# A change to a kernel

A Trainium2 kernel in Tile. Each change is traced through the code before it is run; then its result is given, and at the end why.

## The inputs

From the reference program:

~~~python
kernel_name = 'mk_gnn_preln_d1_gnn_r8_e6f850'
def setup_inputs(seed: int=0):
    np.random.seed(seed)
    _w = jnp.asarray
    def _rec_inputs():
        import jax
        import jax.numpy as jnp
        _gk = jax.random.key(seed)
        x = -0.000202 + 1 * jax.random.normal(jax.random.fold_in(_gk, 1), (12500, 128), jnp.float32)
        _s = jax.random.randint(jax.random.fold_in(_gk, 2), (200000,), 0, 12500, jnp.int32)
        _d = jax.random.randint(jax.random.fold_in(_gk, 3), (200000,), 0, 12500, jnp.int32)
        _loop = jnp.arange(12500, dtype=jnp.int32)
        src = jnp.concatenate([_s, _d, _loop])
        dst = jnp.concatenate([_d, _s, _loop])
        _o = jnp.argsort(dst, stable=True)
        src = src[_o]
        dst = dst[_o]
        edge_attr_20 = -8.62073e-06 + 0.999901 * jax.random.normal(jax.random.fold_in(_gk, 12), (412500, 20), jnp.float32)
        edge_weight = jax.random.uniform(jax.random.fold_in(_gk, 13), (412500,), jnp.float32, 0.0, 0.999999)
        return (x, src, dst, edge_attr_20, edge_weight)
    x, src, dst, edge_attr_20, edge_weight = _rec_inputs()
    def _L0_gnn_setup():
        import jax, jax.numpy as jnp
        import numpy as np
        N_ATOMS = 6250
        N_EDGES = 200000
        N_ATOM_BASIS = 128
        N_RBF = 20
        N_FILTERS = 128
        LOG2 = 0.6931471805599453
        def ssp(x):
            return jax.nn.softplus(x) - LOG2
        key = jax.random.key(seed)
        ks = jax.random.split(key, 16)
        x = jax.random.normal(ks[0], (N_ATOMS, N_ATOM_BASIS), dtype=jnp.float32)
        f_ij = jax.random.normal(ks[1], (N_EDGES, N_RBF), dtype=jnp.float32)
        rcut_ij = jax.random.uniform(ks[2], (N_EDGES,), dtype=jnp.float32)
        idx_i = jnp.sort(jax.random.randint(ks[3], (N_EDGES,), 0, N_ATOMS))
        idx_j = jax.random.randint(ks[4], (N_EDGES,), 0, N_ATOMS)
        s = lambda fi: 1.0 / np.sqrt(fi)
        W_in2f = jax.random.normal(ks[5], (N_ATOM_BASIS, N_FILTERS), dtype=jnp.float32) * s(N_ATOM_BASIS)
        W_f1 = jax.random.normal(ks[6], (N_RBF, N_FILTERS), dtype=jnp.float32) * s(N_RBF)
        b_f1 = jnp.zeros((N_FILTERS,), dtype=jnp.float32)
        W_f2 = jax.random.normal(ks[7], (N_FILTERS, N_FILTERS), dtype=jnp.float32) * s(N_FILTERS)
        b_f2 = jnp.zeros((N_FILTERS,), dtype=jnp.float32)
        W_o1 = jax.random.normal(ks[8], (N_FILTERS, N_ATOM_BASIS), dtype=jnp.float32) * s(N_FILTERS)
        b_o1 = jnp.zeros((N_ATOM_BASIS,), dtype=jnp.float32)
        W_o2 = jax.random.normal(ks[9], (N_ATOM_BASIS, N_ATOM_BASIS), dtype=jnp.float32) * s(N_ATOM_BASIS)
        b_o2 = jnp.zeros((N_ATOM_BASIS,), dtype=jnp.float32)
        return {'x': x, 'f_ij': f_ij, 'rcut_ij': rcut_ij, 'idx_i': idx_i, 'idx_j': idx_j, 'W_in2f': W_in2f, 'W_f1': W_f1, 'b_f1': b_f1, 'W_f2': W_f2, 'b_f2': b_f2, 'W_o1': W_o1, 'b_o1': b_o1, 'W_o2': W_o2, 'b_o2': b_o2}
    _L0_gnn_all = _L0_gnn_setup()
    _L0_gnn_in = {k: v for k, v in _L0_gnn_all.items() if k in ('W_in2f', 'W_f1', 'b_f1', 'W_f2', 'b_f2', 'W_o1', 'b_o1', 'W_o2', 'b_o2')}
    del _L0_gnn_all
    return {'x': x, 'src': src, 'dst': dst, 'edge_attr_20': edge_attr_20, 'edge_weight': edge_weight, 'L0_gnn_W_in2f': _L0_gnn_in['W_in2f'], 'L0_gnn_W_f1': _L0_gnn_in['W_f1'], 'L0_gnn_b_f1': _L0_gnn_in['b_f1'], 'L0_gnn_W_f2': _L0_gnn_in['W_f2'], 'L0_gnn_b_f2': _L0_gnn_in['b_f2'], 'L0_gnn_W_o1': _L0_gnn_in['W_o1'], 'L0_gnn_b_o1': _L0_gnn_in['b_o1'], 'L0_gnn_W_o2': _L0_gnn_in['W_o2'], 'L0_gnn_b_o2': _L0_gnn_in['b_o2']}
~~~

## The kernel

This version passes the check below. Lines that stand in the diff are not repeated here, as marked.

~~~python
from contextlib import ExitStack
# ... lines 2 to 7 stand in the diff
BF16 = mybir.dt.bfloat16
I32 = mybir.dt.int32
AF = mybir.ActivationFunctionType
ALU = mybir.AluOpType
PSUM = bass.MemoryType.PSUM
P = 128
TG = 16
# ... lines 15 to 21 stand in the diff
    return -(-a // b)
@with_exitstack
def gnn_kernel(
    ctx: ExitStack,
    tc: tile.TileContext,
    x: bass.AP,
    src_t: bass.AP,
    dst_t: bass.AP,
    dst_g: bass.AP,
    rcut_t: bass.AP,
    f_t: bass.AP,
    w_in2f: bass.AP,
    w_f1: bass.AP,
    b_f1: bass.AP,
    w_f2: bass.AP,
    b_f2: bass.AP,
    w_o1: bass.AP,
    b_o1: bass.AP,
# ... lines 40 to 45 stand in the diff
    NG, _, RBF, _ = f_t.shape
    NT = NG * TG
    assert D == P and src_t.shape == (P, NT)
    NTILE = ceil_div(N, P)
# ... lines 50 to 55 stand in the diff
    nc.gpsimd.memset(before, 1.0)
    nc.gpsimd.affine_select(out=before, in_=before, compare_op=ALU.is_ge, fill=0.0, base=-1,
                            pattern=[[-1, P]], channel_multiplier=1)
    spare = const.tile([P, 1], F32, name="spare")
    nc.gpsimd.iota(spare, pattern=[[1, 1]], base=N, channel_multiplier=1,
                   allow_small_or_imprecise_dtypes=True)
    half = const.tile([P, 1], F32, name="half")
    nc.vector.memset(half, 0.5)
    eps = const.tile([P, 1], F32, name="eps")
    nc.vector.memset(eps, EPS)
    def load(ap, shape, name):
        t = const.tile(shape, F32, name=name)
        nc.sync.dma_start(t, ap)
        return t
    win = load(w_in2f, [P, P], "win")
    wf2 = load(w_f2, [P, P], "wf2")
    wo1 = load(w_o1, [P, P], "wo1")
    wo2 = load(w_o2, [P, P], "wo2")
    bf1 = load(b_f1[:, None], [P, 1], "bf1")
    bo1 = load(b_o1[:, None], [P, 1], "bo1")
    bf2 = load(b_f2[None, :].to_broadcast([P, P]), [P, P], "bf2")
    bo2 = load(b_o2[None, :].to_broadcast([P, P]), [P, P], "bo2")
    wf1 = const.tile([P, P], F32, name="wf1")
    for j in range(NCHUNK):
        nc.sync.dma_start(wf1[32 * j:32 * j + RBF, :], w_f1)
    def spread(t, n):
        return t[:, None, :].to_broadcast([t.shape[0], n, P])
    prow = const.tile([P, CH], BF16, name="prow")
    nc.gpsimd.iota(prow, pattern=[[0, CH]], base=0, channel_multiplier=1,
# ... lines 85 to 114 stand in the diff
            nc.scalar.dma_start(dg[:n, :], dst_g[g0:g0 + n, :])
            d0 = relp.tile([P, 1], F32, name="d0")
            nc.vector.tensor_copy(d0[:n, :], dg[:n, 0:1])
            rel = relp.tile([P, TG * P], BF16, name="rel")
            nc.vector.tensor_scalar(rel[:n, :], dg[:n, :], d0[:n, :], None, op0=ALU.subtract)
            nc.scalar.dma_start(rel_d[g0:g0 + n, :], rel[:n, :])
# ... lines 121 to 135 stand in the diff
        for c0 in range(0, NTILE, XT):
            n = min(XT, NTILE - c0)
            full = min(n, N // P - c0)
            xb = ln.tile([P, XT, P], F32, name="xb")
            if full < n:
                nc.vector.memset(xb[:, full:n, :], 0.0)
                nc.sync.dma_start(xb[:N % P, full, :], x[(c0 + full) * P:N, :])
            if full:
                nc.sync.dma_start(
                    xb[:, :full, :],
                    x[c0 * P:(c0 + full) * P, :].rearrange("(c p) f -> p c f", p=P),
                )
            st = ln.tile([P, XT, 6], F32, name="st")
            mv = ln.tile([P, XT, 2], F32, name="mv")
            for i in range(n):
                nc.vector.bn_stats(st[:, i, :], xb[:, i, :])
                nc.vector.bn_aggr(mv[:, i, :], st[:, i, :])
            sd = ln.tile([P, XT], F32, name="sd")
            nc.scalar.activation(sd[:, :n], mv[:, :n, 1], AF.Sqrt, bias=eps)
            rs = ln.tile([P, XT], F32, name="rs")
            nc.vector.reciprocal(rs[:, :n], sd[:, :n])
            ve = ln.tile([P, XT], F32, name="ve")
            nc.vector.tensor_scalar(ve[:, :n], mv[:, :n, 1], EPS, -0.5, op0=ALU.add, op1=ALU.mult)
            r2 = ln.tile([P, XT], F32, name="r2")
            nc.vector.tensor_mul(r2[:, :n], rs[:, :n], rs[:, :n])
            nc.vector.tensor_mul(r2[:, :n], r2[:, :n], ve[:, :n])
            nc.vector.scalar_tensor_tensor(rs[:, :n], r2[:, :n], 1.5, rs[:, :n],
                                           op0=ALU.add, op1=ALU.mult)
            hb = ln.tile([P, XT, 3, P], BF16, name="hb")
            for q in range(0, n, QT):
                m = min(QT, n - q)
                xps = ln_ps.tile([P, QT, P], F32, name="xps")
                for i in range(q, q + m):
                    nc.vector.tensor_scalar(xb[:, i, :], xb[:, i, :], mv[:, i, 0:1], rs[:, i:i + 1],
                                            op0=ALU.subtract, op1=ALU.mult)
                    nc.tensor.transpose(xps[:, i - q, :], xb[:, i, :], ident)
                xT = ln.tile([P, QT, P], F32, name="xT")
                nc.scalar.activation(xT[:, :m, :], xps[:, :m, :], AF.Relu)
                hps = ln_ps.tile([P, QT, P], F32, name="hps")
                for i in range(m):
                    nc.tensor.matmul(hps[:, i, :], xT[:, i, :], win, start=True, stop=True)
                nc.scalar.activation(hb[:, q:q + m, 0, :], hps[:, :m, :], AF.Copy)
                left = ln.tile([P, QT, P], F32, name="left")
                nc.vector.tensor_sub(left[:, :m, :], hps[:, :m, :], hb[:, q:q + m, 0, :])
                nc.scalar.activation(hb[:, q:q + m, 1, :], left[:, :m, :], AF.Copy)
                nc.vector.tensor_sub(hb[:, q:q + m, 2, :], left[:, :m, :], hb[:, q:q + m, 1, :])
            nc.sync.dma_start(
                h3[c0 * P:(c0 + n) * P, :].rearrange("(c p) f -> p c f", p=P),
                hb[:, :n, :, :].rearrange("p c k f -> p c (k f)"),
            )
        none = ln.tile([P, 3 * P], BF16, name="none")
        nc.vector.memset(none, 0.0)
        nc.sync.dma_start(h3[NTILE * P:, :], none)
# ... lines 189 to 244 stand in the diff
                nc.sync.dma_start(f[32 * j:32 * j + RBF, :],
                                  f_t[bass.ds(g, 1), j].rearrange("b k n -> k (b n)"))
            ends = []
            for name, t in (("src", src_t), ("dst", dst_t)):
                e = edge.tile([P, TG], I32, name=name)
                nc.sync.dma_start(e, t[:, bass.ds(g * TG, TG)])
                ends.append(e)
            rcut = edge.tile([P, TG], F32, name="rcut")
            nc.sync.dma_start(rcut, rcut_t[:, bass.ds(g * TG, TG)])
            src = edge.tile([P, TG], F32, name="src_f")
            nc.vector.tensor_copy(src, ends[0])
# ... lines 256 to 262 stand in the diff
            softplus_end(a, r)
            count = edge.tile([P, TG], F32, name="count")
            other = edge.tile([P, TG], F32, name="other")
            row = edge.tile([P, TG], I32, name="row")
            for t in range(TG):
                c, i = divmod(t, QT)
                nodes = psum.tile([P, P], F32, name="nodes")
                nc.tensor.transpose(nodes, src[:, t:t + 1].to_broadcast([P, P]), ident)
                same = quad.tile([P, P], F32, name="same")
                nc.vector.tensor_scalar(same, nodes, src[:, t:t + 1], rcut[:, t:t + 1],
                                        op0=ALU.is_equal, op1=ALU.mult)
                mark = quad.tile([P, P], F32, name="mark")
                nc.vector.scalar_tensor_tensor(mark, nodes, src[:, t:t + 1], before,
                                               op0=ALU.is_equal, op1=ALU.mult,
                                               accum_out=count[:, t:t + 1])
                one = slice(t, t + 1)
                nc.vector.tensor_scalar(other[:, one], src[:, one], -1.0, spare,
                                        op0=ALU.mult, op1=ALU.add)
                nc.vector.scalar_tensor_tensor(other[:, one], count[:, one], 0.0, other[:, one],
                                               op0=ALU.is_gt, op1=ALU.mult)
                nc.vector.tensor_add(row[:, one], other[:, one], src[:, one])
                near = quad.tile([P, 3, P], BF16, name="near")
                nc.gpsimd.indirect_dma_start(
                    out=near.rearrange("p k f -> p (k f)"), out_offset=None, in_=h3[:, :],
                    in_offset=bass.IndirectOffsetOnAxis(ap=ends[1][:, one], axis=0))
                v = psum.tile([P, P], F32, name="v")
                nc.tensor.matmul(v, r[:, c, i * P:(i + 1) * P], wf2, start=True, stop=True)
                hg = quad.tile([P, P], F32, name="hg")
                nc.vector.tensor_add(hg, near[:, 1, :], near[:, 2, :])
                nc.vector.tensor_add(hg, hg, near[:, 0, :])
                m = quad.tile([P, P], F32, name="m")
                nc.vector.tensor_add(m, v, bf2)
                nc.vector.tensor_mul(m, m, hg)
                acc = psum.tile([P, P], F32, name="acc")
                nc.tensor.matmul(acc, same, m, start=True, stop=True)
                o = quad.tile([P, P], F32, name="o")
                nc.scalar.activation(o, acc, AF.Copy)
# ... lines 300 to 426 stand in the diff
    import concourse.bacc as bacc
    from concourse.bass_utils import run_bass_kernel_spmd
    x = np.ascontiguousarray(inputs["x"])
    edge_attr = np.asarray(inputs["edge_attr_20"])
# ... lines 431 to 447 stand in the diff
        arrays[name] = np.ascontiguousarray(inputs[f"L0_gnn_{name}"])
    nc = bacc.Bacc("TRN2", target_bir_lowering=False, num_devices=1)
    args = [
        nc.dram_tensor(f"in_{k}", a.shape, mybir.dt.from_np(a.dtype), kind="ExternalInput").ap()
        for k, a in arrays.items()
# ... lines 453 to 458 stand in the diff
~~~

## The check

Each version is built for the chip and then run in the instruction-level simulator with its race detector on. The run must end, and the outputs must be finite and agree with the reference within bounds. A version can fail by a data race, a semaphore race, a deadlock, NaN or inf, wrong values, a read of memory that it has not written, or a refusal by the build. The simulator fills memory that was never written with NaN and refuses most reads of bytes that still belong to an earlier tile. Tile gives a tile its slot at its first write; tiles of one tag take their slots in the order in which the code first writes them, while other ready work may be reordered; a deadlock over slots is found when the kernel is built.

## Change 1, to the kernel above

~~~diff
--- before.py
+++ after.py
@@ -2,6 +2,7 @@
 import concourse.bass as bass
 import concourse.tile as tile
 from concourse import mybir
+from concourse.ap import dram_disjoint_views
 from concourse.masks import make_identity
 from concourse._compat import with_exitstack
 F32 = mybir.dt.float32
@@ -15,7 +16,11 @@
 CH = 512
 NCHUNK = TG * P // CH
 QT = CH // P
-NSUM = 4
+SEGS = (66, 66, 54, 16)
+RW = P + 1
+VIEWS = 16
+ZR = 16
+BIG = float(1 << 20)
 EPS = 1e-5
 XT = 14
 def ceil_div(a, b):
@@ -40,6 +45,7 @@
     w_o2: bass.AP,
     b_o2: bass.AP,
     out: bass.AP,
+    n_edges: int,
 ):
     nc = tc.nc
     N, D = x.shape
@@ -50,6 +56,26 @@
     SUMT = ceil_div(N + P, P)
     parts = next(n for n in range(3, SUMT + 1) if SUMT % n == 0)
     const = ctx.enter_context(tc.tile_pool(name="const", bufs=1))
+    NBLK = NTILE
+    QB = QT * NBLK
+    assert sum(SEGS) == NG
+    NCH = ceil_div(n_edges, CH)
+    class Segment:
+        def __init__(self, k):
+            self.g0 = sum(SEGS[:k])
+            self.c0 = self.g0 * NCHUNK
+            self.c1 = min((self.g0 + SEGS[k]) * NCHUNK, NCH)
+            mean = SEGS[k] * TG * P / QT * P / N
+            spare = QT * TG / 2 * (1 - SEGS[k] / NG)
+            self.cap = ceil_div(mean + spare + 4 * mean ** 0.5, P // QT) * (P // QT)
+            self.cap = int(self.cap)
+            self.T = self.cap * QT // P
+            def low(m):
+                return max(0, int(m - spare / 2 - 5 * m ** 0.5)) // ZR * ZR
+            self.low = low(mean)
+            self.low_last = low(mean * (N % P or P) / P)
+            self.table = tc.dram_tile([QB * self.cap, RW], F32, name=f"slots{k}")
+            self.views = dram_disjoint_views(self.table[:, :], VIEWS)
     ident = const.tile([P, P], F32, name="ident")
     make_identity(nc, ident)
     before = const.tile([P, P], F32, name="before")
@@ -85,30 +111,50 @@
                    allow_small_or_imprecise_dtypes=True)
     ones = const.tile([P, 1], F32, name="ones")
     nc.vector.memset(ones, 1.0)
-    rcut_sb = const.tile([P, NT], F32, name="rcut_sb")
-    nc.scalar.dma_start(rcut_sb, rcut_t)
-    src_f = const.tile([P, NT], F32, name="src_f")
     h3 = tc.dram_tile([(NTILE + 1) * P, 3 * P], BF16, name="h3")
     rel_d = tc.dram_tile([NG, TG * P], BF16, name="rel_d")
     first = const.tile([1, NG], I32, name="first")
     nc.sync.dma_start(first, dst_g[:, 0:1].rearrange("g o -> o g"))
     flag = const.tile([1, 1], I32, name="flag")
-    sums = [tc.dram_tile([SUMT * P, P], F32, name=f"sums{k}") for k in range(NSUM)]
-    with tc.tile_pool(name="prep", bufs=1) as prep:
-        src_i = prep.tile([P, NT], I32, name="src_i")
-        nc.scalar.dma_start(src_i, src_t)
-        nc.vector.tensor_copy(src_f, src_i)
-        zero = prep.tile([P, SUMT // parts * P], F32, name="zero")
-        nc.gpsimd.memset(zero, 0.0)
-        for t in sums:
-            rows = t[:, :].rearrange("(p a c) f -> a p (c f)", p=P, a=parts)
-            for a in range(parts):
-                nc.scalar.dma_start(rows[a], zero)
+    after = const.tile([P, P], BF16, name="after")
+    nc.gpsimd.memset(after, 1.0)
+    nc.gpsimd.affine_select(out=after, in_=after, compare_op=ALU.is_ge, fill=0.0, base=-1,
+                            pattern=[[1, P]], channel_multiplier=-1)
+    nc.vector.scalar_tensor_tensor(after, ident, BIG, after, op0=ALU.mult, op1=ALU.add)
+    less = const.tile([P, P], BF16, name="less")
+    nc.vector.tensor_scalar(less, after, -1.0, None, op0=ALU.mult)
+    ones_b = const.tile([P, P], BF16, name="ones_b")
+    nc.vector.memset(ones_b, 1.0)
+    ones_f = const.tile([P, P], F32, name="ones_f")
+    nc.vector.memset(ones_f, 1.0)
+    blocks = const.tile([P, NBLK], BF16, name="blocks")
+    nc.gpsimd.iota(blocks, pattern=[[1, NBLK]], base=0, channel_multiplier=0,
+                   allow_small_or_imprecise_dtypes=True)
+    places = const.tile([P, P], F32, name="places")
+    nc.gpsimd.iota(places, pattern=[[1, P]], base=0, channel_multiplier=0,
+                   allow_small_or_imprecise_dtypes=True)
+    pcol = const.tile([P, 1], F32, name="pcol")
+    nc.gpsimd.iota(pcol, pattern=[[0, 1]], base=0, channel_multiplier=1,
+                   allow_small_or_imprecise_dtypes=True)
+    bf2_p = const.tile([3, P], BF16, name="bf2_p")
+    left = const.tile([1, P], F32, name="bf2_left")
+    for k in range(3):
+        part = const.tile([1, P], BF16, name=f"bf2_{k}")
+        nc.vector.tensor_copy(part, left if k else bf2[0:1, :])
+        if k < 2:
+            nc.vector.tensor_sub(left, left if k else bf2[0:1, :], part)
+        nc.sync.dma_start(bf2_p[k:k + 1, :], part)
+    zero = const.tile([P, ZR * RW], F32, name="zero")
+    nc.gpsimd.memset(zero, 0.0)
+    bad = const.tile([1, 3 * len(SEGS) + 1], F32, name="bad")
+    nc.vector.memset(bad, 0.0)
+    sums = tc.dram_tile([SUMT * P, P], F32, name="sums")
+    segs = [Segment(k) for k in range(len(SEGS))]
     with tc.tile_pool(name="rel", bufs=2) as relp, tc.tile_pool(
         name="rel_ps", bufs=1, space=PSUM
     ) as rel_ps:
-        bad = relp.tile([P, 4], F32, name="bad", bufs=1)
-        nc.vector.memset(bad, 0.0)
+        out_of = relp.tile([P, 4], F32, name="out_of", bufs=1)
+        nc.vector.memset(out_of, 0.0)
         for k, g0 in enumerate(range(0, NG, P)):
             n = min(P, NG - g0)
             dg = relp.tile([P, TG * P], I32, name="dg")
@@ -121,15 +167,15 @@
             ends = relp.tile([P, 2], F32, name="ends")
             nc.vector.tensor_reduce(ends[:n, 0:1], rel[:n, :], axis=mybir.AxisListType.X, op=ALU.max)
             nc.vector.tensor_reduce(ends[:n, 1:2], rel[:n, :], axis=mybir.AxisListType.X, op=ALU.min)
-            nc.vector.tensor_scalar(bad[:n, 2 * k:2 * k + 1], ends[:n, 0:1], float(P), None,
+            nc.vector.tensor_scalar(out_of[:n, 2 * k:2 * k + 1], ends[:n, 0:1], float(P), None,
                                     op0=ALU.is_ge)
-            nc.vector.tensor_scalar(bad[:n, 2 * k + 1:2 * k + 2], ends[:n, 1:2], 0.0, None,
+            nc.vector.tensor_scalar(out_of[:n, 2 * k + 1:2 * k + 2], ends[:n, 1:2], 0.0, None,
                                     op0=ALU.is_lt)
         worst = relp.tile([P, 1], F32, name="worst", bufs=1)
-        nc.vector.tensor_reduce(worst, bad, axis=mybir.AxisListType.X, op=ALU.max)
+        nc.vector.tensor_reduce(worst, out_of, axis=mybir.AxisListType.X, op=ALU.max)
         nbad = rel_ps.tile([1, 1], F32, name="nbad")
         nc.tensor.matmul(nbad, worst, ones, start=True, stop=True)
-        nc.vector.tensor_copy(flag, nbad)
+        nc.vector.tensor_copy(bad[:, 3 * len(SEGS):], nbad)
     with tc.tile_pool(name="ln", bufs=2) as ln, tc.tile_pool(
         name="ln_ps", bufs=2, space=PSUM
     ) as ln_ps:
@@ -189,56 +235,45 @@
     tc.keep_in_program_order(nc.scalar.preload_act_table_set("natural_log_exp_and_others"))
     def softplus_parts(a, r, z, bias):
         nc.scalar.activation(a, z, AF.Abs, bias=bias)
-        nc.vector.tensor_scalar(r, z, bias, 0.0, op0=ALU.add, op1=ALU.max)
+        nc.scalar.activation(r, z, AF.Relu, bias=bias)
     def softplus_end(a, r):
         nc.scalar.activation(a, a, AF.Exp, scale=-1.0)
         nc.scalar.activation(a, a, AF.Ln, bias=half, scale=0.5)
         nc.vector.tensor_add(r, r, a)
-    def finish(sums, edge, quad, psum):
-        for t0 in range(0, NTILE, QT):
-            n = min(QT, NTILE - t0)
-            n0 = t0 * P
-            full = min(n, N // P - t0)
-            rest = N - n0 - full * P if full < n else 0
-            s = edge.tile([P, len(sums), QT, P], F32, name="s_out", tag="s_out")
-            for k, table in enumerate(sums):
-                nc.sync.dma_start(s[:, k, :n, :],
-                                  table[n0:n0 + n * P, :].rearrange("(c p) f -> p c f", p=P))
-            xo = quad.tile([P, QT, P], F32, name="xo")
-            pieces = []
-            if full:
-                pieces.append((P, slice(0, full), slice(n0, n0 + full * P)))
-            if rest:
-                pieces.append((rest, slice(full, n), slice(n0 + full * P, N)))
-            for p, cs, rows in pieces:
-                nc.scalar.dma_start(xo[:p, cs, :], x[rows, :].rearrange("(c p) f -> p c f", p=p))
-            for k in range(1, len(sums)):
-                nc.vector.tensor_add(s[:, 0, :n, :], s[:, 0, :n, :], s[:, k, :n, :])
-            tps = psum.tile([P, QT, P], F32, name="t_out", tag="nodes")
-            for i in range(n):
-                nc.tensor.transpose(tps[:, i, :], s[:, 0, i, :], ident)
-            sT = quad.tile([P, QT, P], F32, name="sT", tag="m")
-            nc.scalar.activation(sT[:, :n, :], tps[:, :n, :], AF.Copy)
-            z = psum.tile([P, QT, P], F32, name="z_out", tag="z", bufs=1)
-            nc.tensor.matmul(z[:, :n, :], wo1, sT[:, :n, :], start=True, stop=True)
-            a = edge.tile([P, QT, P], F32, name="a_out", tag="a")
-            r = edge.tile([P, QT, P], F32, name="r_out", tag="r")
-            softplus_parts(a[:, :n, :], r[:, :n, :], z[:, :n, :], bo1)
-            softplus_end(a[:, :n, :], r[:, :n, :])
-            v = psum.tile([P, QT, P], F32, name="v_out", tag="v")
-            for i in range(n):
-                nc.tensor.matmul(v[:, i, :], r[:, i, :], wo2, start=True, stop=True)
-            for p, cs, rows in pieces:
-                xi = xo[:p, cs, :]
-                nc.vector.tensor_add(xi, xi, spread(bo2[:p, :], xi.shape[1]))
-                nc.vector.tensor_add(xi, xi, v[:p, cs, :])
-                nc.sync.dma_start(out[rows, :].rearrange("(c p) f -> p c f", p=p), xi)
-    def anyway(sums, edge, quad, psum):
-        zero = edge.tile([P, SUMT // parts * P], F32, name="zero", bufs=1)
-        nc.vector.memset(zero, 0.0)
+    def finish(t0, n, sT, edge, quad, psum):
+        n0 = t0 * P
+        full = min(n, N // P - t0)
+        rest = N - n0 - full * P if full < n else 0
+        xo = quad.tile([P, QT, P], F32, name="xo")
+        pieces = []
+        if full:
+            pieces.append((P, slice(0, full), slice(n0, n0 + full * P)))
+        if rest:
+            pieces.append((rest, slice(full, n), slice(n0 + full * P, N)))
+        for p, cs, rows in pieces:
+            nc.scalar.dma_start(xo[:p, cs, :], x[rows, :].rearrange("(c p) f -> p c f", p=p))
+        z = psum.tile([P, 2, CH], F32, name="z_out", tag="z", bufs=1)[:, 0, :n * P]
+        nc.tensor.matmul(z, wo1, sT, start=True, stop=True)
+        a = edge.tile([P, QT, P], F32, name="a_out", tag="a")
+        r = edge.tile([P, QT, P], F32, name="r_out", tag="r")
+        a_n = a[:, :n, :].rearrange("p c f -> p (c f)")
+        r_n = r[:, :n, :].rearrange("p c f -> p (c f)")
+        softplus_parts(a_n, r_n, z, bo1)
+        softplus_end(a_n, r_n)
+        v = psum.tile([P, QT, P], F32, name="v_out", tag="v")
+        for i in range(n):
+            nc.tensor.matmul(v[:, i, :], r[:, i, :], wo2, start=True, stop=True)
+        for p, cs, rows in pieces:
+            xi = xo[:p, cs, :]
+            nc.vector.tensor_add(xi, xi, spread(bo2[:p, :], xi.shape[1]))
+            nc.vector.tensor_add(xi, xi, v[:p, cs, :])
+            nc.sync.dma_start(out[rows, :].rearrange("(c p) f -> p c f", p=p), xi)
+    def anyway(edge, quad, psum):
+        none = edge.tile([P, SUMT // parts * P], F32, name="none", bufs=1)
+        nc.vector.memset(none, 0.0)
         rows = sums[:, :].rearrange("(p a c) f -> a p (c f)", p=P, a=parts)
         for a in range(parts):
-            nc.sync.dma_start(rows[a], zero)
+            nc.sync.dma_start(rows[a], none)
         with tc.For_i(0, NG, 1) as g:
             f = edge.tile([P, CH], F32, name="f")
             for j in range(NCHUNK):
@@ -256,7 +291,7 @@
             a = edge.tile([P, NCHUNK, CH], F32, name="a")
             r = edge.tile([P, NCHUNK, CH], F32, name="r")
             for c in range(NCHUNK):
-                z = psum.tile([P, CH], F32, name="z", bufs=1)
+                z = psum.tile([P, 2, CH], F32, name="z", bufs=1)[:, 0, :]
                 nc.tensor.matmul(z, wf1[32 * c:32 * c + RBF, :], f[32 * c:32 * c + RBF, :],
                                  start=True, stop=True)
                 softplus_parts(a[:, c, :], r[:, c, :], z, bf1)
@@ -300,127 +335,247 @@
                 nc.gpsimd.indirect_dma_start(
                     out=sums[:, :], out_offset=bass.IndirectOffsetOnAxis(ap=row[:, one], axis=0),
                     in_=o, in_offset=None, compute_op=ALU.add)
-        finish([sums], edge, quad, psum)
+        for t0 in range(0, NTILE, QT):
+            n = min(QT, NTILE - t0)
+            o = quad.tile([P, QT, P], F32, name="s_out")
+            nc.sync.dma_start(o[:, :n, :], sums[t0 * P:(t0 + n) * P, :].rearrange("(c p) f -> p c f", p=P))
+            tps = psum.tile([P, QT, P], F32, name="t_out", tag="nodes")
+            for i in range(n):
+                nc.tensor.transpose(tps[:, i, :], o[:, i, :], ident)
+            sT = quad.tile([P, QT, P], F32, name="sT")
+            nc.scalar.activation(sT[:, :n, :], tps[:, :n, :], AF.Copy)
+            finish(t0, n, sT[:, :n, :].rearrange("p c f -> p (c f)"), edge, quad, psum)
     with tc.tile_pool(name="edge", bufs=2) as edge, tc.tile_pool(
         name="quad", bufs=3
-    ) as quad, tc.tile_pool(name="psum", bufs=2, space=PSUM) as psum:
-        NB = 2 if NG % 2 == 0 else 1
-        loaded = {}
+    ) as quad, tc.tile_pool(name="psum", bufs=2, space=PSUM) as psum, tc.tile_pool(
+        name="state", bufs=1
+    ) as state, tc.tile_pool(name="state_ps", bufs=1, space=PSUM) as state_ps:
+        NB = 2
+        SB = 8
+        kept = {}
+        agg = state.tile([P, NBLK, P], F32, name="agg")
+        free = state_ps.tile([P, CH], F32, name="free")[:, :QB]
+        free_v = free.rearrange("p (t b) -> p t b", b=NBLK)
+        def clear(seg):
+            v = seg.table[:, :].rearrange("(b t c) f -> b t (c f)", t=QT, c=seg.cap)
+            todo = []
+            def put(b, e, low, high):
+                for r in range(low, high, ZR):
+                    n = min(ZR, high - r) * RW
+                    todo.append((v[b:e, :, r * RW:r * RW + n],
+                                 zero[:e - b, None, :n].to_broadcast([e - b, QT, n])))
+            put(0, NBLK, seg.low, seg.cap)
+            put(NBLK - 1, NBLK, seg.low_last, seg.low)
+            return todo
         class Group:
             def __init__(self, g):
-                self.t0 = g * TG
+                self.g = g
+                self.seg = next(s for s in segs if s.g0 * NCHUNK <= g * NCHUNK < s.c1)
+                self.n = min(NCHUNK, NCH - g * NCHUNK)
                 if g % NB == 0:
                     f = edge.tile([P, NB, CH], F32, name="f")
                     for j in range(NCHUNK):
                         nc.sync.dma_start(f[32 * j:32 * j + RBF, :, :],
                                           f_t[g:g + NB, j].rearrange("b k n -> k b n"))
-                    loaded[g // NB] = f
-                self.f = loaded[g // NB][:, g % NB, :]
+                    kept["f"] = f
+                self.f = kept["f"][:, g % NB, :]
                 self.rel = edge.tile([P, TG * P], BF16, name="rel")
                 nc.sync.dma_start(self.rel, rel_d[g:g + 1, :].to_broadcast([P, TG * P]))
                 self.near = edge.tile([P, 3, P], BF16, name="near")
                 with ExitStack() as order:
-                    if "near" in loaded:
-                        order.enter_context(tc.issue_after(loaded["near"]))
+                    if "near" in kept:
+                        order.enter_context(tc.issue_after(kept["near"]))
                     start = nc.sync.value_load(first[0:1, g:g + 1], min_val=0, max_val=N - 1)
-                loaded["near"] = nc.sync.dma_start(self.near.rearrange("p k f -> p (k f)"),
-                                                   h3[bass.ds(start, P), :]).ins
+                kept["near"] = nc.sync.dma_start(self.near.rearrange("p k f -> p (k f)"),
+                                                 h3[bass.ds(start, P), :]).ins
+                if g % SB == 0:
+                    w = min(SB, NG - g) * TG
+                    cols = slice(g * TG, g * TG + w)
+                    src_i = edge.tile([P, SB * TG], I32, name="src_i")
+                    nc.sync.dma_start(src_i[:, :w], src_t[:, cols])
+                    rcut = edge.tile([P, SB * TG], F32, name="rcut")
+                    nc.sync.dma_start(rcut[:, :w], rcut_t[:, cols])
+                    part = edge.tile([P, SB * TG], I32, name="part")
+                    nc.vector.tensor_scalar(part[:, :w], src_i[:, :w], 7, None,
+                                            op0=ALU.logical_shift_right)
+                    blk = edge.tile([P, SB * TG], BF16, name="blk")
+                    nc.vector.tensor_copy(blk[:, :w], part[:, :w])
+                    nc.vector.tensor_scalar(src_i[:, :w], src_i[:, :w], P - 1, None,
+                                            op0=ALU.bitwise_and)
+                    place = edge.tile([P, SB * TG], F32, name="place")
+                    nc.vector.tensor_copy(place[:, :w], src_i[:, :w])
+                    kept["cols"] = rcut, blk, place
+                cols = slice(g % SB * TG, (g % SB + 1) * TG)
+                self.rcut, self.blk, self.place = (t[:, cols] for t in kept["cols"])
                 self.a = edge.tile([P, NCHUNK, CH], F32, name="a")
                 self.r = edge.tile([P, NCHUNK, CH], F32, name="r")
-                self.same = edge.tile([P, TG, P], F32, name="same")
-                self.count = edge.tile([P, TG], F32, name="count")
-                self.row = edge.tile([P, TG], I32, name="row")
-            def pick(self, c):
+                self.inb = edge.tile([P, TG, NBLK], BF16, name="inb")
+                self.top = edge.tile([P, TG], F32, name="top")
+                self.slot = edge.tile([P, TG], I32, name="slot")
+            def hidden(self, c):
+                z = psum.tile([P, 2, CH], F32, name="z", bufs=1)
+                for k in range(2):
+                    rows = slice(32 * (c + k), 32 * (c + k) + RBF)
+                    nc.tensor.matmul(z[:, k, :], wf1[rows, :], self.f[rows, :],
+                                     start=True, stop=True)
+                softplus_parts(self.a[:, c:c + 2, :], self.r[:, c:c + 2, :], z, bf1)
+            def hidden_end(self):
+                softplus_end(self.a[:, :self.n, :], self.r[:, :self.n, :])
+            def rank(self, c):
+                seg = self.seg
+                if c == 0:
+                    nc.vector.tensor_tensor(
+                        self.inb, blocks[:, None, :].to_broadcast([P, TG, NBLK]),
+                        self.blk[:, :, None].to_broadcast([P, TG, NBLK]), op=ALU.is_equal)
+                inb = self.inb[:, c * QT:(c + 1) * QT, :].rearrange("p t b -> p (t b)")
+                if self.g * NCHUNK + c == seg.c0:
+                    begin = state.tile([NBLK, QB], F32, name="begin")
+                    at = state.tile([NBLK, 1], F32, name="begin_at")
+                    for t in range(QT):
+                        nc.vector.tensor_scalar(at, pcol[:NBLK, :], float(QT * seg.cap),
+                                                float(t * seg.cap), op0=ALU.mult, op1=ALU.add)
+                        nc.vector.tensor_scalar(begin[:, t * NBLK:(t + 1) * NBLK],
+                                                ident[:NBLK, :NBLK], at, None, op0=ALU.mult)
+                    nc.tensor.matmul(free, ones_f[:NBLK, :], begin, start=True, stop=False,
+                                     skip_group_check=True)
+                    kept["begin"] = state.tile([1, QB], F32, name="begin_row")
+                    nc.scalar.activation(kept["begin"], free[0:1, :], AF.Copy)
+                else:
+                    self.pass_on()
+                nc.tensor.matmul(free, after, inb, start=False, stop=False, skip_group_check=True)
+                nc.vector.tensor_reduce(self.top[:, c * QT:(c + 1) * QT], free_v,
+                                        axis=mybir.AxisListType.X, op=ALU.max)
+                kept["inb"] = inb
+                if self.g * NCHUNK + c == seg.c1 - 1:
+                    self.pass_on()
+                    self.count()
+                if c == self.n - 1:
+                    w = self.n * QT
+                    nc.vector.tensor_scalar(self.slot[:, :w], self.top[:, :w], BIG,
+                                            float(QB * seg.cap - 1),
+                                            op0=ALU.subtract, op1=ALU.min)
+            def pass_on(self):
+                for m in (less, ones_b):
+                    nc.tensor.matmul(free, m, kept["inb"], start=False, stop=False,
+                                     skip_group_check=True)
+            def count(self):
+                used = state.tile([1, QT, NBLK], F32, name="used")
+                nc.vector.tensor_sub(used.rearrange("p t b -> p (t b)"), free[0:1, :],
+                                     kept["begin"])
+                ext = state.tile([1, 3], F32, name="ext")
+                k = 3 * segs.index(self.seg)
+                X = mybir.AxisListType.XY
+                nc.vector.tensor_reduce(ext[:, 0:1], used, axis=X, op=ALU.max)
+                nc.vector.tensor_reduce(ext[:, 1:2], used[:, :, :NBLK - 1], axis=X, op=ALU.min)
+                nc.vector.tensor_reduce(ext[:, 2:3], used[:, :, NBLK - 1:], axis=X, op=ALU.min)
+                for i, (op, limit) in enumerate(((ALU.is_gt, self.seg.cap),
+                                                 (ALU.is_lt, self.seg.low),
+                                                 (ALU.is_lt, self.seg.low_last))):
+                    nc.vector.tensor_scalar(bad[:, k + i:k + i + 1], ext[:, i:i + 1],
+                                            float(limit), None, op0=op)
+            def message(self, c):
                 at = quad.tile([P, CH], BF16, name="at")
                 nc.vector.tensor_tensor(at, self.rel[:, c * CH:(c + 1) * CH], prow, op=ALU.is_equal)
-                return at
-            def hidden(self, c):
-                z = psum.tile([P, CH], F32, name="z", bufs=1)
-                nc.tensor.matmul(z, wf1[32 * c:32 * c + RBF, :], self.f[32 * c:32 * c + RBF, :],
-                                 start=True, stop=True)
-                softplus_parts(self.a[:, c, :], self.r[:, c, :], z, bf1)
-            def hidden_end(self):
-                softplus_end(self.a, self.r)
-            def compare(self, c):
-                nodes = psum.tile([P, QT, P], F32, name="nodes")
+                picked = psum.tile([P, QT, P], F32, name="picked")
                 for i in range(QT):
-                    t = self.t0 + c * QT + i
-                    nc.tensor.transpose(nodes[:, i, :], src_f[:, t:t + 1].to_broadcast([P, P]), ident)
+                    for k in range(3):
+                        nc.tensor.matmul(picked[:, i, :], at[:, i * P:(i + 1) * P],
+                                         self.near[:, k, :], start=k == 0, stop=k == 2)
+                hg = quad.tile([P, QT, P], F32, name="hg")
                 for i in range(QT):
                     j = c * QT + i
-                    t = self.t0 + j
-                    nc.vector.tensor_scalar(self.same[:, j, :], nodes[:, i, :], src_f[:, t:t + 1],
-                                            rcut_sb[:, t:t + 1], op0=ALU.is_equal, op1=ALU.mult)
-                    mark = quad.tile([P, P], F32, name="mark")
-                    nc.vector.scalar_tensor_tensor(mark, nodes[:, i, :], src_f[:, t:t + 1], before,
-                                                   op0=ALU.is_equal, op1=ALU.mult,
-                                                   accum_out=self.count[:, j:j + 1])
-            def compare_end(self):
-                nodes = src_f[:, self.t0:self.t0 + TG]
-                other = quad.tile([P, TG], F32, name="other")
-                nc.vector.tensor_scalar(other, nodes, -1.0, spare, op0=ALU.mult, op1=ALU.add)
-                nc.vector.scalar_tensor_tensor(other, self.count, 0.0, other,
-                                               op0=ALU.is_gt, op1=ALU.mult)
-                nc.vector.tensor_add(self.row, other, nodes)
-            def message(self, c):
+                    nc.scalar.activation(hg[:, i, :], picked[:, i, :], AF.Copy,
+                                         scale=self.rcut[:, j:j + 1])
                 v = psum.tile([P, QT, P], F32, name="v")
+                nc.tensor.matmul(v.rearrange("p t f -> p (t f)"), ones_b[:3, :], spread(bf2_p, QT),
+                                 start=True, stop=False, skip_group_check=True)
                 for i in range(QT):
                     nc.tensor.matmul(v[:, i, :], self.r[:, c, i * P:(i + 1) * P], wf2,
-                                     start=True, stop=True)
-                at = self.pick(c)
-                hg = psum.tile([P, QT, P], F32, name="hg", bufs=1)
-                for i in range(QT):
-                    for k in range(3):
-                        nc.tensor.matmul(hg[:, i, :], at[:, i * P:(i + 1) * P], self.near[:, k, :],
-                                         start=k == 0, stop=k == 2)
-                m = quad.tile([P, QT, P], F32, name="m")
-                nc.vector.tensor_add(m, v, spread(bf2, QT))
-                nc.vector.tensor_mul(m, m, hg)
-                return m
-            def scatter(self, c, m):
-                acc = psum.tile([P, QT, P], F32, name="acc")
-                for i in range(QT):
-                    nc.tensor.matmul(acc[:, i, :], self.same[:, c * QT + i, :], m[:, i, :],
-                                     start=True, stop=True)
-                o = quad.tile([P, QT, P], F32, name="o", bufs=4)
-                nc.scalar.activation(o, acc, AF.Copy)
+                                     start=False, stop=True, skip_group_check=True)
+                o = quad.tile([P, QT, RW], F32, name="o", bufs=5)
+                nc.vector.tensor_copy(o[:, :, P], self.place[:, c * QT:(c + 1) * QT])
+                nc.vector.tensor_mul(o[:, :, :P], v, hg)
+                views = self.seg.views
                 for i in range(QT):
                     j = c * QT + i
                     nc.gpsimd.indirect_dma_start(
-                        out=sums[j % NSUM][:, :],
-                        out_offset=bass.IndirectOffsetOnAxis(ap=self.row[:, j:j + 1], axis=0),
+                        out=views[j % VIEWS],
+                        out_offset=bass.IndirectOffsetOnAxis(ap=self.slot[:, j:j + 1], axis=0),
                         in_=o[:, i, :],
                         in_offset=None,
-                        compute_op=ALU.add,
                     )
-        def front(group, c):
-            group.compare(c)
-            group.hidden(c)
-            if c == NCHUNK - 1:
-                group.compare_end()
-                group.hidden_end()
-        now = Group(0)
-        for c in range(NCHUNK):
-            front(now, c)
-        for g in range(NG):
-            after = Group(g + 1) if g + 1 < NG else None
-            held = None
-            for c in range(NCHUNK):
-                m = now.message(c)
-                if held is not None:
-                    now.scatter(*held)
-                held = (c, m)
-                if after is not None:
-                    front(after, c)
-            now.scatter(*held)
-            now = after
-        finish(sums, edge, quad, psum)
+        def collect(seg, b):
+            i = b % QT
+            if i == 0:
+                kept["acc"] = psum.tile([P, QT, P], F32, name="acc", bufs=1)
+            acc = kept["acc"]
+            T = seg.T
+            most = max(s.T for s in segs)
+            m = edge.tile([P, most, RW], F32, name="slots", bufs=3)
+            nc.sync.dma_start(m[:, :T, :].rearrange("p t f -> p (t f)"),
+                              seg.table[b * T * P:(b + 1) * T * P, :]
+                              .rearrange("(p t) f -> p (t f)", t=T))
+            to = edge.tile([P, most, P], F32, name="to")
+            nc.vector.tensor_tensor(to[:, :T, :], places[:, None, :].to_broadcast([P, T, P]),
+                                    m[:, :T, P:].to_broadcast([P, T, P]), op=ALU.is_equal)
+            for t in range(T):
+                nc.tensor.matmul(acc[:, i, :], m[:, t, :P], to[:, t, :],
+                                 start=t == 0, stop=t == T - 1)
+            if i == QT - 1 or b == NBLK - 1:
+                b0 = b - i
+                sums_b = agg[:, b0:b + 1, :]
+                if seg is segs[0]:
+                    nc.scalar.activation(sums_b, acc[:, :i + 1, :], AF.Copy)
+                else:
+                    nc.vector.tensor_add(sums_b, sums_b, acc[:, :i + 1, :])
+                if seg is segs[-1]:
+                    finish(b0, i + 1, sums_b.rearrange("p c f -> p (c f)"), edge, quad, psum)
+        groups = {}
+        def front(k):
+            if k >= NCH:
+                return
+            g, c = divmod(k, NCHUNK)
+            if c == 0:
+                groups[g] = Group(g)
+            now = groups[g]
+            now.rank(c)
+            if c % 2 == 0:
+                now.hidden(c)
+            if c == now.n - 1:
+                now.hidden_end()
+        for to, zeros in clear(segs[0]):
+            nc.scalar.dma_start(to, zeros)
+        for k in range(NCHUNK):
+            front(k)
+        for s, seg in enumerate(segs):
+            side = []
+            if s + 1 < len(segs):
+                side += [lambda d=d: nc.sync.dma_start(d[0], d[1]) for d in clear(segs[s + 1])]
+            first_clear = len(side)
+            span = seg.c1 - seg.c0
+            at = {}
+            for i, f in enumerate(side):
+                at.setdefault(seg.c0 + i * (span - 8) // first_clear, []).append(f)
+            if s:
+                for b in range(NBLK):
+                    at.setdefault(seg.c0 + 8 + b * (span - 12) // NBLK, []).append(
+                        lambda b=b: collect(segs[s - 1], b))
+            for k in range(seg.c0, seg.c1):
+                groups[k // NCHUNK].message(k % NCHUNK)
+                front(k + NCHUNK)
+                for f in at.get(k, ()):
+                    f()
+        for b in range(NBLK):
+            collect(segs[-1], b)
+        worst = state.tile([1, 1], F32, name="worst")
+        nc.vector.tensor_reduce(worst, bad, axis=mybir.AxisListType.X, op=ALU.max)
+        nc.vector.tensor_copy(flag, worst)
     missed = nc.values_load(flag[0:1, 0:1], min_val=0, max_val=P)
     with tc.If(missed > 0):
         with tc.tile_pool(name="any_e", bufs=2) as edge, tc.tile_pool(
             name="any_q", bufs=2
         ) as quad, tc.tile_pool(name="any_ps", bufs=2, space=PSUM) as psum:
-            anyway(sums[0], edge, quad, psum)
+            anyway(edge, quad, psum)
 _WEIGHTS = ["W_in2f", "W_f1", "b_f1", "W_f2", "b_f2", "W_o1", "b_o1", "W_o2", "b_o2"]
 def kernel(**inputs):
     import numpy as np
@@ -431,17 +586,20 @@
     n_edges, n_rbf = edge_attr.shape
     size = TG * P
     pad = -n_edges % size
-    def by_partition(a, mode):
-        a = np.pad(np.asarray(a), (0, pad), mode=mode)
+    def padded(a, spread=0):
+        more = np.arange(pad, dtype=a.dtype) * spread % x.shape[0]
+        return np.concatenate([np.asarray(a), more.astype(a.dtype)])
+    def by_partition(a):
         return np.ascontiguousarray(a.reshape(-1, P).T)
+    dst = np.pad(np.asarray(inputs["dst"]), (0, pad), mode="edge")
     f_t = np.pad(edge_attr, ((0, pad), (0, 0)))
     f_t = f_t.reshape(-1, NCHUNK, CH, n_rbf).transpose(0, 1, 3, 2)
     arrays = {
         "x": x,
-        "src_t": by_partition(inputs["src"], "edge"),
-        "dst_t": by_partition(inputs["dst"], "edge"),
-        "dst_g": np.pad(np.asarray(inputs["dst"]), (0, pad), mode="edge").reshape(-1, size),
-        "rcut_t": by_partition(inputs["edge_weight"], "constant"),
+        "src_t": by_partition(padded(inputs["src"], P)),
+        "dst_t": by_partition(dst),
+        "dst_g": dst.reshape(-1, size),
+        "rcut_t": by_partition(padded(inputs["edge_weight"])),
         "f_t": np.ascontiguousarray(f_t),
     }
     for name in _WEIGHTS:
@@ -453,6 +611,6 @@
     ]
     args.append(nc.dram_tensor("out_0", x.shape, F32, kind="ExternalOutput").ap())
     with tile.TileContext(nc) as tc:
-        gnn_kernel(tc, *args)
+        gnn_kernel(tc, *args, n_edges)
     r = run_bass_kernel_spmd(nc, [{f"in_{k}": a for k, a in arrays.items()}], core_ids=[0])
     return r.results[0]["out_0"]
~~~

### Trace

1. Hunks in order.
- Import of `dram_disjoint_views`; constants `SEGS`, `RW = 129`, `VIEWS`, `ZR`, `BIG = 2^20`; argument `n_edges`.
- `Segment`: DRAM tables `slots{k}` of `[QB*cap, 129]`, 16 views each.
- Constants: `after`, `less`, `ones_b`, `blocks`, `places`, `bf2_p`, `zero`, `bad`; one `sums`.
- Rel check: `bad` renamed `out_of`; `nbad` goes to `bad[:, 12:]`.
- `softplus_parts`: Relu moves to ScalarE. `finish` takes `sT`; tag `z` becomes `[P, 2, CH]`.
- `anyway`: `none`, new output loop.
- Main loop: `rank`, `message`, `collect`, `clear`; PSUM `free` in `state_ps`; plain indirect scatter.
- Host padding of `src` and `edge_weight`.

2. Sizes. 412500 edges pad to 202 × 2048 = 413696, so NG = 202 = sum(SEGS). NCH = ceil(412500/512) = 806. NTILE = NBLK = 98, QB = 392, N % P = 84. Group 201 has n = 806 − 804 = 2. Segment chunks: 0–264, 264–528, 528–744, 744–806. Segment 0: mean 346.0, spare 21.5, 4√mean 74.4, cap 448, T 14, low 240, low_last 128. Segment 3: mean 83.9, spare 29.5, cap 160, T 5, low(83.9) = 23 → 16, low_last 0.

3. PSUM banks, main block. `z` 4 KiB × 1 = 2 banks; `picked` 2; `v` (shared with `v_out`) 2; `acc` 1; `free` 1. Total 8 of 8. In `anyway`: `z` 2, `nodes` 2, `v` 2, `acc` 2 = 8, opened after the main pools close. Both fit exactly.

4. Do the two matmuls of `hidden` collide? For c = 0 they use rows 0–19 and 32–51, which are different row tiles, and write `z[:, 0, :]` and `z[:, 1, :]`. Each slice is 512 fp32, one whole bank. The Trainium skill, PSUM — Partial Sum Buffer, forbids different row tiles only within one bank at once, and these are separate banks. For group 201 only `hidden(0)` runs, and `hidden_end` reads `[:, :2]`, exactly what was written.

5. SBUF per partition, roughly. `agg` 50176 B. `edge`: f 8192, rel 8192, near 1536, five column tiles about 4600, a 16384, r 16384, inb 6272, slots 3 × 7224 = 21672, to 14336: about 98 KB. `quad`: at 3072, hg 6144, o 10320, xo 6144. `state` extras about 5 KB; printed `const` about 16 KB. Sum near 195 KB against about 208 KiB (212992 B), a margin above 5 KiB.

6. Accumulation in `free`. At `seg.c0`, `start=True` writes `b*4*cap + t*cap` into column (t, b) on all 128 partitions. `after[p, j]` is 1 where j − p − 1 ≥ 0, plus 2^20 on the diagonal, exact in bf16. The matmul adds to row m the count of earlier partitions in block b, plus BIG if m itself is in b. The max picks the own block, and `top − BIG` is base + rank. `pass_on` subtracts that and adds the column total. All values stay below 2^20 + 175616 < 2^24, exact. The same skill page states that a matmul without `first_mm` adds where the bit is set and that a synchronised mid-group read is allowed. `free` has its own bank, so no other `start` clears its bits. At segment end `pass_on` and `count` run before the next `start=True`.

7. The `v` group. The bias matmul (`ones_b[:3]`, K = 3) writes all 512 columns with `start=True`; four matmuls then add to disjoint quarters. These depend on the same tile and start at row 0. `bf2_p` rows 0–2 are written by DMA from `part`, and `left` is written at k = 0 before its read at k = 1. `tensor_mul(o, v, hg)` has one PSUM input only.

8. Are slots unique, and is every table row written? Each cell (b, t) hands out base, base+1, and so on, distinct while the count stays ≤ cap. `clear` zeroes rows low..cap for all blocks and low_last..low for block 97. Rows under low are written by the scatter if the count ≥ low. Segment 0: 240 lies 5.7σ under 346. Edges within a segment are sorted by `dst`, so self loops cluster in the segment's own blocks and other blocks see about 3% fewer, 335, still 5.2σ above 240. Own blocks gain about 32 per cell, some 368, with 448 4.2σ above. Segment 3 has 62 chunks, mean near 79: own blocks gain up to 32, giving about 111 against 160; 16 is far below. Padding in chunk 805 (172 edges) has src = 128·i mod 12500, spread over blocks, with weight 0. Counts stay within bounds with high likelihood, so `collect` reads written rows and `bad` stays 0.

9. Zero rows in `collect` carry place 0 and data 0, adding nothing. Block b's rows are `b*T*P` onward, with T·P = 4·cap, matching the base. `acc[:, i, :]` = mᵀ·to is [feature, node], the layout `finish` needs as `sT`. Each `start=t == 0` clears bits of finished neighbours only; their data stays readable. Last trip: b = 97, i = 1, b0 = 96, n = 2, full = 1, rest = 84.

10. DRAM ordering. Scatters write `views[j % 16]`; clears and `collect` use `seg.table`. Scatters through different views touch disjoint rows by step 8, and they overwrite zeroed rows, so they need the clears first. The Trainium skill, DMA: Bandwidth & Descriptors, states that a shared queue does not order DMAs; only completion waits do. The views are cut from `self.table[:, :]`, the tile the clears and loads name, and the code writes clears before scatters and scatters before `collect`. The body of `dram_disjoint_views` is left out. The clears themselves name disjoint column ranges, and only their source is broadcast.

11. Slot lifetimes with `bufs=2`. `front(k + 4)` follows `message(k)`, so Group g+1 is created after message(4g), when group g−1 is finished. `f` for g = 2 is loaded after `hidden` of group 1. Column tiles for g = 8 arrive while set 0 is live, two slots. In segment 3, collects run from k = 752 to 801; `z_out`, `a_out`, `r_out` appear only after the loop. In `collect`, `finish` runs only for `segs[-1]`, so no third live `a` arises. `begin_row` (bufs 1) is last read by `count` before its rewrite. `inb` of group g is last read in `rank(0)` of g+1 at the latest. No cycle forms.

12. Names. `first`, `spare` and `left`: the local `spare` stays inside `Segment`; `at` and `to` in the outer loop are separate from method locals; `after` is no longer rebound to a Group. `ceil_div` on floats gives 14.0 × 32, cast to int. `flag` is written from `worst`, 0. `blocks` up to 97 is exact in bf16.

13. Weighing. No fault certain on every schedule appears. Possible ones, ranked: a refusal of a new operand form such as the bf16 `iota` or `is_equal` output (`prow` and `at` have these forms); a DRAM race around the views; a count outside low or cap. The riskiest new access is the `collect` load of `seg.table`, closed by `put(0, NBLK, seg.low, seg.cap)` together with the counts of step 8. The forecast is a pass.

Verdict before the run: it passes the check (chance of passing: 66 in 100).

### Result

The version passed the check. It also gave the right result on a Trainium2 chip.

## Why change 1 passed

A near version read memory that it had not written, or went out of bounds:

~~~text
RuntimeError: Attempt to read data for sbuf tensor top_49903 (id: 4808) accessed memory that's potentially conflicting with
  - top_49197 (line 413, id: 4732)
~~~

From that version to this one:

~~~diff
--- before.py
+++ after.py
@@ -451,5 +451,7 @@
                     self.count()
                 if c == self.n - 1:
-                    nc.vector.tensor_scalar(self.slot, self.top, BIG, float(QB * seg.cap - 1),
+                    w = self.n * QT
+                    nc.vector.tensor_scalar(self.slot[:, :w], self.top[:, :w], BIG,
+                                            float(QB * seg.cap - 1),
                                             op0=ALU.subtract, op1=ALU.min)
             def pass_on(self):
~~~

The tightest place is the last group. `NCH` = ceil(412500/512) = 806 and NG = 202, so group 201 has `self.n` = 806 − 804 = 2. `rank` runs only for c = 0 and 1, and `tensor_reduce(self.top[:, c * QT:(c + 1) * QT], free_v, ...)` writes columns 0–7 of the 16 in `top`.

The line `w = self.n * QT` gives 8, so `tensor_scalar(self.slot[:, :w], self.top[:, :w], ...)` reads only written columns. `message` then reads `self.slot[:, j:j + 1]` for j ≤ 7, inside that range. In groups 0–200, w = 16 and every column is written.

The near version read `self.top` whole. `top` has two slots in `edge`, so columns 8–15 still belonged to an earlier `top`. The message names that pair, `top_49903` against `top_49197`, likely groups 201 and 199. The deciding rule is the check's, and the message shows it: most reads of bytes that still belong to an earlier tile are refused, this one among them.

In the near version no scatter of group 201 reads `slot[:, 8:]`, so the stale values would likely not reach the output on a chip (not run). The version after change 1 gave the right result on a chip.

The trace in hindsight. The forecast was right, but no step examined the line the near version broke. Step 2 found n = 2 for group 201 and step 4 applied it to `hidden_end`, never to `top` and `slot`. Step 13 named the `collect` load as riskiest instead. Step 5 is false in "printed `const` about 16 KB": the printed tiles sum to 18304 B before padding, so the total is near 196.7 KB, still under about 208 KiB. Step 10 rested on the left-out `dram_disjoint_views`, step 8 on estimated counts. The run settles the operand forms and that no race was reported. It does not show whether `bad` stayed 0, since `anyway` is written to recompute the output when it does not.

To carry over. When a change gives the last group fewer chunks than the others, list every per-group tile written chunk by chunk. Check that each group-wide read of such a tile is cut to the written width, since the rest of a rotating slot still holds an earlier tile.
